# A change to a kernel

A Trainium2 kernel in Tile for eight cores. Each change is traced through the code before it is run; then its result is given, and at the end why.

## The inputs

From the reference program:

~~~python
kernel_name = 'mk_macaron_d1_jaxref_r8_862635'
~~~

The reference program's inputs, by name, type and shape, before any split over the cores:

~~~text
L0_attn_x: bfloat16 [4, 512, 128]
L0_attn_Wq: bfloat16 [128, 128]
L0_attn_Wk: bfloat16 [128, 128]
L0_attn_Wv: bfloat16 [128, 128]
L0_attn_Wo: bfloat16 [128, 128]
L0_ffn_Wqkv: bfloat16 [6, 128, 3072]
L0_ffn_q_scale: bfloat16 [6, 64]
L0_ffn_k_scale: bfloat16 [6, 64]
L0_ffn_Wo: bfloat16 [6, 1024, 128]
L0_ffn_ln_g: bfloat16 [6, 128]
L0_ffn_ln_b: bfloat16 [6, 128]
L0_ffn_W1: bfloat16 [6, 128, 682]
L0_ffn_b1: bfloat16 [6, 682]
L0_ffn_W2: bfloat16 [6, 341, 128]
L0_ffn_b2: bfloat16 [6, 128]
~~~

## The kernel

This version passes the check below.

~~~python
import numpy as np
import ml_dtypes
from concourse import bass, mybir
AF = mybir.ActivationFunctionType
OP = mybir.AluOpType
F32 = mybir.dt.float32
BF = mybir.dt.bfloat16
ACT = mybir.EngineType.Activation
RG = [list(range(8))]
DEPTH, HEADS, DH, INNER, DI = 6, 16, 64, 1024, 341
NT, HALO = 128, 32
NK = NT + HALO
DINC = [128, 128, 85]
def input_shard_spec():
    return {"L0_attn_x": ("core_a", ("core_b", "hbm"), None)}
def _tables():
    half = np.arange(0, 64, 2, dtype=np.float64)
    inv_freq = 1.0 / 10000.0 ** (half / 64)
    base = (half + 0.4 * 64) / (1.4 * 64)
    pos = np.arange(-HALO, NT, dtype=np.float64)
    ang = pos[None, :] * inv_freq[:, None]
    sc = base[:, None] ** ((pos[None, :] - 48.0) / 16.0)
    cos, sin = np.cos(ang), np.sin(ang)
    def rows(lo, hi):
        return np.concatenate([lo, hi, lo, hi], 0)
    qc = rows(cos * sc, cos * sc)
    qs = rows(-sin * sc, sin * sc)
    kc = rows(cos / sc, cos / sc)
    ks = rows(-sin / sc, sin / sc)
    return np.stack([qc, qs, kc, ks], 1)
def _bf(a):
    return np.ascontiguousarray(a).astype(ml_dtypes.bfloat16)
def _masks():
    kap = np.arange(64)
    q = np.arange(32)
    bad = ~((q[:, None] <= kap[None, :]) & (kap[None, :] <= q[:, None] + 32))
    m = np.zeros((2, 64, 128), np.float32)
    for s in range(2):
        for eo in range(2):
            for r in range(2):
                b = bad.copy()
                if s == 0 and eo == 0 and r == 0:
                    b = b | (kap[None, :] < 32)
                m[s, eo * 32:eo * 32 + 32, r * 64:r * 64 + 64] = np.where(b, -10000.0, 0.0)
    full = np.stack([m[0 if c % 4 == 0 else 1] for c in range(8)])
    return np.concatenate([full, full], 1)
def kernel(tc, ins, outs):
    nc = tc.nc
    V, S, G, T = nc.vector, nc.scalar, nc.gpsimd, nc.tensor
    pid_sp = nc.sync.partition_id()
    pid_v = nc.vector.partition_id()
    pid_g = nc.gpsimd.partition_id()
    with tc.tile_pool(name="cst", bufs=1) as cst, tc.tile_pool(name="wts", bufs=1) as wts, \
            tc.tile_pool(name="st", bufs=1) as st, tc.tile_pool(name="wk", bufs=2) as wk, \
            tc.psum_pool(name="ps", bufs=4) as ps, tc.psum_pool(name="ps2", bufs=1) as ps2:
        def pbank(b=0):
            return ps.tile([128, 512], F32, name="pb")
        S.preload_act_table_set("natural_log_exp_and_others")
        xin = cst.tile([128, 2, 128], BF, name="xin")
        nc.sync.dma_start(out=xin[:], in_=ins["L0_attn_x"].rearrange("b s h -> s b h"))
        eye = cst.tile([128, 128], BF, name="eye")
        nc.sync.dma_start(out=eye[:], in_=nc.inline_tensor(_bf(np.eye(128)), "c_eye")[:])
        cen = cst.tile([128, 128], BF, name="cen")
        nc.sync.dma_start(out=cen[:], in_=nc.inline_tensor(_bf(np.eye(128) - 1.0 / 128), "c_cen")[:])
        onesd = cst.tile([128, 128], BF, name="onesd")
        V.memset(onesd[:], 1.0 / 128)
        ones = cst.tile([128, 64], BF, name="ones")
        V.memset(ones[:], 1.0)
        flag = cst.tile([128, 1], F32, name="flag")
        fl = np.ones((8, 128, 1), np.float32)
        fl[0] = fl[4] = 0
        nc.sync.dma_start(out=flag[:], in_=nc.inline_tensor(fl, "c_flag")[bass.ds(pid_sp, 1)].rearrange("a p f -> (a p) f"))
        maskA = cst.tile([128, 128], BF, name="maskA")
        nc.sync.dma_start(out=maskA[:], in_=nc.inline_tensor(_bf(_masks()), "c_mask")[bass.ds(pid_sp, 1)].rearrange("a p f -> (a p) f"))
        eye2 = cst.tile([128, 64], BF, name="eye2")
        nc.sync.dma_start(out=eye2[:], in_=nc.inline_tensor(_bf(np.concatenate([np.eye(64)] * 2)), "c_eye2")[:])
        tab0 = cst.tile([128, 4, NK], BF, name="tab0")
        nc.sync.dma_start(out=tab0[:], in_=nc.inline_tensor(_bf(_tables()), "c_tab")[:])
        sel = np.zeros((128, 4, 8), np.float32)
        selT = np.zeros((128, 4, 128), np.float32)
        for hp in range(4):
            for e in range(2):
                sel[e * 64:e * 64 + 64, hp, 2 * hp + e] = 1
                selT[2 * hp + e, hp, e * 64:e * 64 + 64] = 1
        selt = cst.tile([128, 4, 8], BF, name="selt")
        nc.sync.dma_start(out=selt[:], in_=nc.inline_tensor(_bf(sel), "c_sel")[:])
        selTt = cst.tile([128, 4, 128], BF, name="selTt")
        nc.sync.dma_start(out=selTt[:], in_=nc.inline_tensor(_bf(selT), "c_selT")[:])
        indn = np.zeros((128, 2, 384), np.float32)
        for r in range(12):
            g, c = (r % 6) // 3, r % 3
            indn[r, g, 128 * c:128 * c + 128] = 1
        ind = cst.tile([128, 2, 384], BF, name="ind")
        nc.sync.dma_start(out=ind[:], in_=nc.inline_tensor(_bf(indn), "c_ind")[:])
        b_ln = cst.tile([128, 1], F32, name="b_ln")
        V.memset(b_ln[:], 1e-5)
        b_nrm = cst.tile([128, 1], F32, name="b_nrm")
        V.memset(b_nrm[:], 1e-24)
        b_att = cst.tile([128, 1], F32, name="b_att")
        V.memset(b_att[:], 1e-6)
        rowsd = {}
        for nm, n in (("L0_ffn_q_scale", 64), ("L0_ffn_k_scale", 64), ("L0_ffn_ln_g", 128),
                      ("L0_ffn_ln_b", 128), ("L0_ffn_b1", 2 * DI), ("L0_ffn_b2", 128)):
            t = cst.tile([DEPTH, n], BF, name="r" + nm)
            nc.scalar.dma_start(out=t[:], in_=ins[nm][:, :])
            rowsd[nm] = t
        srow = cst.tile([DEPTH, 4, 128], BF, name="srow")
        for i, nm in enumerate(("L0_ffn_q_scale", "L0_ffn_k_scale")):
            src = rowsd[nm]
            for e in range(2):
                V.tensor_copy(srow[:, 2 * i, 64 * e:64 * e + 64], src[:])
                V.tensor_copy(srow[:, 2 * i + 1, 64 * e:64 * e + 32], src[:, 32:64])
                V.tensor_copy(srow[:, 2 * i + 1, 64 * e + 32:64 * e + 64], src[:, 0:32])
        scol = cst.tile([128, 4, DEPTH], F32, name="scol")
        gcol = cst.tile([128, DEPTH], F32, name="gcol")
        bcol = cst.tile([128, DEPTH], BF, name="bcol")
        b2col = cst.tile([128, DEPTH], F32, name="b2col")
        b1col = cst.tile([128, 6, DEPTH], F32, name="b1col")
        V.memset(b1col[:], 0.0)
        pv = pbank()
        for i in range(4):
            T.matmul(pv[:, 6 * i:6 * i + 6], srow[:, i, :], eye[0:6, 0:6], start=True, stop=True)
        T.matmul(pv[:, 24:30], rowsd["L0_ffn_ln_g"][:], eye[0:6, 0:6], start=True, stop=True)
        T.matmul(pv[:, 30:36], rowsd["L0_ffn_ln_b"][:], eye[0:6, 0:6], start=True, stop=True)
        T.matmul(pv[:, 36:42], rowsd["L0_ffn_b2"][:], eye[0:6, 0:6], start=True, stop=True)
        for g in range(2):
            for c in range(3):
                o = g * DI + c * 128
                n = DINC[c]
                T.matmul(pv[0:n, 42 + 6 * (3 * g + c):48 + 6 * (3 * g + c)], rowsd["L0_ffn_b1"][:, o:o + n], eye[0:6, 0:6], start=True, stop=True)
        V.tensor_copy(scol[:], pv[:, 0:24].rearrange("p (a l) -> p a l", a=4))
        V.tensor_copy(gcol[:], pv[:, 24:30])
        V.tensor_copy(bcol[:], pv[:, 30:36])
        V.tensor_copy(b2col[:], pv[:, 36:42])
        for g in range(2):
            for c in range(3):
                n = DINC[c]
                V.tensor_copy(b1col[0:n, 3 * g + c, :], pv[0:n, 42 + 6 * (3 * g + c):48 + 6 * (3 * g + c)])
        W = {}
        def load_layer(l):
            wq = wts.tile([128, 3 * INNER], BF, name=f"wqkv{l}")
            nc.sync.dma_start(out=wq[:], in_=ins["L0_ffn_Wqkv"][l])
            wo = wts.tile([128, 8, 128], BF, name=f"wo{l}")
            nc.sync.dma_start(out=wo[:], in_=ins["L0_ffn_Wo"][l].rearrange("(a p) c -> p a c", p=128))
            w1r = wk.tile([128, 2 * DI], BF, name="w1r", bufs=1)
            nc.sync.dma_start(out=w1r[:], in_=ins["L0_ffn_W1"][l])
            w2 = wts.tile([128, 3, 128], BF, name=f"w2{l}")
            G.memset(w2[:, 2, :], 0.0)
            for c in range(3):
                nc.sync.dma_start(out=w2[0:DINC[c], c, :], in_=ins["L0_ffn_W2"][l, c * 128:c * 128 + DINC[c], :])
            W[l] = dict(wq=wq, wo=wo, w1r=w1r, w2=w2)
        def prep_layer(l):
            d = W[l]
            wq, w1r = d["wq"], d["w1r"]
            wp = wts.tile([128, 2 * INNER], BF, name=f"wp{l}")
            i4 = wq[:, 0:2 * INNER].rearrange("p (h a f) -> p h a f", a=2, f=32)
            o4 = wp[:].rearrange("p (h a f) -> p h a f", a=2, f=32)
            G.tensor_copy(o4[:, :, 0, :], i4[:, :, 1, :])
            G.tensor_copy(o4[:, :, 1, :], i4[:, :, 0, :])
            tab = wts.tile([128, 4, NK], BF, name=f"tbl{l}")
            for i in range(4):
                V.tensor_scalar(tab[:, i, :], tab0[:, i, :], scol[:, i, l:l + 1], None, OP.mult)
            w1 = wts.tile([128, 6, 128], BF, name=f"w1{l}")
            G.memset(w1[:, 2, :], 0.0)
            G.memset(w1[:, 5, :], 0.0)
            b1 = wts.tile([128, 6], F32, name=f"b1{l}")
            pb = pbank()
            for g in range(2):
                for c in range(3):
                    n, o = DINC[c], g * DI + c * 128
                    V.tensor_scalar(w1[:, 3 * g + c, 0:n], w1r[:, o:o + n], gcol[:, l:l + 1], None, OP.mult)
                    T.matmul(pb[0:n, 3 * g + c:3 * g + c + 1], w1r[:, o:o + n], bcol[:, l:l + 1], start=True, stop=True)
            V.tensor_copy(b1[:], b1col[:, :, l])
            for g in range(2):
                for c in range(3):
                    n = DINC[c]
                    V.tensor_tensor(b1[0:n, 3 * g + c:3 * g + c + 1], pb[0:n, 3 * g + c:3 * g + c + 1], b1[0:n, 3 * g + c:3 * g + c + 1], OP.add)
            b1h = wts.tile([128, 12], BF, name=f"b1h{l}")
            V.tensor_copy(b1h[:, 0:6], b1[:])
            V.tensor_tensor(b1h[:, 6:12], b1[:], b1h[:, 0:6], OP.subtract)
            pt = pbank()
            T.matmul(pt[0:12, 0:128], b1h[:], eye[:], start=True, stop=True)
            b1r = wts.tile([128, 128], BF, name=f"b1r{l}")
            G.memset(b1r[:], 0.0)
            V.tensor_copy(b1r[0:12, :], pt[0:12, 0:128])
            d.update(wp=wp, tab=tab, w1=w1, b1r=b1r)
        xT = {}
        for b in range(2):
            pt = pbank()
            T.matmul(pt[:, 0:128], xin[:, b, :], eye[:], start=True, stop=True)
            t = st.tile([128, 128], F32, name=f"xT{b}")
            V.tensor_copy(t[:], pt[:, 0:128])
            xT[b] = t
        def layernorm(b, xb, out_ap):
            pc = pbank(b)
            T.matmul(pc[:, 0:128], cen[:], xb, start=True, stop=True)
            sq = wk.tile([128, 128], BF, name="lnsq")
            S.activation(sq[:], pc[:, 0:128], AF.Square)
            pvv = pbank(b)
            T.matmul(pvv[:, 0:128], onesd[:], sq[:], start=True, stop=True)
            lv = wk.tile([128, 128], F32, name="lnv")
            S.activation(lv[:], pvv[:, 0:128], AF.Ln, bias=b_ln[:])
            rs = wk.tile([128, 128], F32, name="lnr")
            S.activation(rs[:], lv[:], AF.Exp, scale=-0.5)
            V.tensor_tensor(out_ap, pc[:, 0:128], rs[:], OP.mult)
        state = {}
        rrs = []
        for b in range(2):
            rrs.append([])
            for hf in range(2):
                t = st.tile([128, NT + NK], BF, name=f"rr{b}{hf}")
                V.memset(t[:], 0.0)
                rrs[b].append(t)
        xs_bufs, xs_turn = {}, {}
        for tag, n0 in (("xs", HALO), ("xf", 0)):
            for b in range(2):
                xs_bufs[tag, b] = []
                for i in range(2):
                    t = st.tile([128, n0 + NT + 1], BF, name=f"{tag}{b}{i}")
                    V.memset(t[:], 0.0)
                    xs_bufs[tag, b].append(t)
        def put_xs(b, x, n0, tag, mid):
            i = xs_turn[tag, b] = xs_turn.get((tag, b), 1) ^ 1
            xs = xs_bufs[tag, b][i]
            with tc.high_priority():
                G.tensor_copy(xs[0:64, n0:n0 + NT], x[0:64, :])
                G.tensor_copy(xs[64:128, n0 + 1:n0 + 1 + NT], x[64:128, :])
            return xs
        def exchange(b, xs, n0, width):
            msg = wk.tile([128, 8, width], BF, name=f"msg{width}{b}")
            lo = n0 + NT + 1 - width
            src = xs[:, lo:lo + width]
            with tc.collective(replica_groups=RG, shared_outs=[msg[:]], sems=1) as cc:
                (recv,) = cc.sems
                inc = cc.remote_dma_broadcast_einops(msg[:], src, remote_sem=recv, repeat="R p f -> S p R f")
                cc.wait_inc(recv, inc, acquire=[msg[:]])
            slot = bass.ds((pid_g + 7) % 8, 1)
            with tc.high_priority():
                if width > 1:
                    G.tensor_scalar(xs[:, 0:width - 1], msg[:, slot, 0:width - 1].rearrange("p a f -> p (a f)"), flag[:], None, OP.mult)
                G.tensor_scalar(xs[64:128, n0:n0 + 1], msg[64:128, slot, width - 1:width].rearrange("p a f -> p (a f)"), flag[64:128, :], None, OP.mult)
        def inter(gens, lag):
            t = [lag * i for i in range(len(gens))]
            live = list(range(len(gens)))
            now = 0.0
            while live:
                i = min(live, key=lambda k: t[k])
                if t[i] > now:
                    yield t[i] - now
                    now = t[i]
                try:
                    t[i] += next(gens[i])
                except StopIteration:
                    live.remove(i)
            if max(t) > now:
                yield max(t) - now
        def proj(w, off, hps, rhs, n, bank, c0):
            for i, hp in enumerate(hps):
                T.matmul(bank[:, c0 + n * i:c0 + n * i + n], w[:, off + 128 * hp:off + 128 * hp + 128], rhs, start=True, stop=True)
        def attn_half(hf, d, b, xs, qT, kT, vv, oT, hk, hsq):
            wq, wp, tab = d["wq"], d["wp"], d["tab"]
            own = xs[:, HALO:NK]
            hps = range(4 * hf, 4 * hf + 4)
            sq = wk.tile([128, 4, 2 * NT], BF, name=f"sq_{b}", bufs=1)
            def tb(i):
                return tab[:, i, HALO:NK].unsqueeze(1).to_broadcast([128, 4, NT])
            prods = []
            for s in range(2):
                pa, pb = pbank(b), pbank(b)
                proj(wq, s * INNER, hps, own, NT, pa, 0)
                proj(wp, s * INNER, hps, own, NT, pb, 0)
                qr = wk.tile([128, 4, NT], BF, name=f"qr{s}_{b}", bufs=1)
                S.copy(qr[:], pa[:].rearrange("p (a n) -> p a n", a=4))
                V.tensor_tensor(sq[:, :, s * NT:s * NT + NT], qr[:], qr[:], OP.mult)
                c = wk.tile([128, 4, NT], BF, name=f"rc{s}_{b}")
                sn = wk.tile([128, 4, NT], BF, name=f"rs{s}_{b}", bufs=1)
                V.tensor_tensor(sn[:], pb[:].rearrange("p (a n) -> p a n", a=4), tb(2 * s + 1), OP.mult)
                V.tensor_tensor(c[:], qr[:], tb(2 * s), OP.mult)
                V.tensor_tensor(c[:], c[:], sn[:], OP.add)
                prods.append(c)
                yield 2.5
            pn = pbank(b)
            for i in range(4):
                T.matmul(pn[0:8, 0:2 * NT], selt[:, i, :], sq[:, i, :], start=(i == 0), stop=(i == 3))
            for i in range(4):
                T.matmul(pn[0:8, 2 * NT:NT + NK], selt[:, i, :], hsq[:, 4 * hf + i, :], start=(i == 0), stop=(i == 3))
            lnn = wk.tile([8, NT + NK], F32, name=f"lnn_{b}", bufs=1)
            S.activation(lnn[:], pn[0:8, 0:NT + NK], AF.Ln, bias=b_nrm[0:8, :])
            rr = rrs[b][hf]
            S.activation(rr[0:8, :], lnn[:], AF.Exp, scale=-0.5)
            yield 2.0
            for (c0, n, src, dst) in ((0, NT, prods[0][:], qT[:, 4 * hf:4 * hf + 4, :]),
                                      (NT, NT, prods[1][:], kT[:, 4 * hf:4 * hf + 4, HALO:NK]),
                                      (2 * NT, HALO, hk[:, 4 * hf:4 * hf + 4, :], kT[:, 4 * hf:4 * hf + 4, 0:HALO])):
                pr = pbank(b)
                for i in range(4):
                    T.matmul(pr[:, n * i:n * i + n], selTt[:, i, :], rr[:, c0:c0 + n], start=True, stop=True)
                V.tensor_tensor(dst, src, pr[:, 0:4 * n].rearrange("p (a n) -> p a n", a=4), OP.mult)
            yield 2.0
            for eo in range(2):
                pvb = pbank(b)
                T.matmul(pvb[:], xs[:, 32 * eo:32 * eo + 128], wq[:, 2 * INNER + 512 * hf:2 * INNER + 512 * hf + 512], start=True, stop=True)
                S.copy(vv[:, eo, 512 * hf:512 * hf + 512], pvb[:])
            yield 2.0
            pS = ps2.tile([128, 2, 512], F32, name=f"pO{b}")
            for e in range(2):
                T.matmul(pS[:, e, 0:256].rearrange("p (a n) -> p a n", a=4), maskA[64 * e:64 * e + 64, :],
                         eye2[64 * e:64 * e + 64, :].unsqueeze(1).to_broadcast([64, 4, 64]), start=True, stop=True, tile_position=(64 * e, 0))
            for i, hp in enumerate(hps):
                for w in range(4):
                    r, eo = w // 2, w % 2
                    for e in range(2):
                        T.matmul(pS[64 * r:64 * r + 64, e, 64 * i + 32 * eo:64 * i + 32 * eo + 32],
                                 kT[64 * e:64 * e + 64, hp, 32 * w:32 * w + 64], qT[64 * e:64 * e + 64, hp, 32 * w:32 * w + 32],
                                 start=False, stop=True, tile_position=(64 * e, 64 * r), skip_group_check=True)
            pt = wk.tile([128, 2, 256], BF, name="pt")
            S.activation(pt[:], pS[:, :, 0:256], AF.Exp, scale=8.0)
            yield 2.0
            pO = pS
            for e in range(2):
                for r in range(2):
                    T.matmul(pO[64 * e:64 * e + 64, r, 256:512], ones[64 * r:64 * r + 64, :], pt[64 * r:64 * r + 64, e, :],
                             start=True, stop=True, tile_position=(64 * r, 64 * e))
            for i, hp in enumerate(hps):
                for eo in range(2):
                    for e in range(2):
                        for r in range(2):
                            T.matmul(pO[64 * e:64 * e + 64, r, 64 * i + 32 * eo:64 * i + 32 * eo + 32],
                                     vv[64 * r:64 * r + 64, eo, 64 * (2 * hp + e):64 * (2 * hp + e) + 64],
                                     pt[64 * r:64 * r + 64, e, 64 * i + 32 * eo:64 * i + 32 * eo + 32],
                                     start=True, stop=True, tile_position=(64 * r, 64 * e))
            ll = wk.tile([128, 2, 256], F32, name="ll")
            S.activation(ll[:], pO[:, :, 256:512], AF.Ln)
            rl = wk.tile([128, 2, 256], BF, name="rl")
            S.activation(rl[:], ll[:], AF.Exp, scale=-1.0)
            V.tensor_tensor(oT[:, 4 * hf:4 * hf + 4].rearrange("p a r n -> p r a n"),
                            pO[:, :, 0:256].rearrange("p r (a n) -> p r a n", a=4),
                            rl[:].rearrange("p r (a n) -> p r a n", a=4), OP.mult)
            yield 3.5
        def attn_layer(b, l):
            d = W[l]
            wq, wp, tab = d["wq"], d["wp"], d["tab"]
            x = state[b]
            xs = put_xs(b, x, HALO, "xs", False)
            exchange(b, xs, HALO, HALO + 1)
            yield 4.0
            own = xs[:, HALO:NK]
            qT = wk.tile([128, 8, NT], BF, name=f"qT{b}", bufs=1)
            kT = wk.tile([128, 8, NK], BF, name=f"kT{b}", bufs=1)
            vv = wk.tile([128, 2, INNER], BF, name=f"vv{b}", bufs=1)
            oT = wk.tile([128, 8, 2, 64], BF, name=f"oT{b}", bufs=1)
            ph, ph2 = pbank(b), pbank(b)
            proj(wq, INNER, range(8), xs[:, 0:HALO], HALO, ph, 0)
            proj(wp, INNER, range(8), xs[:, 0:HALO], HALO, ph2, 0)
            def tb8(i):
                return tab[:, i, 0:HALO].unsqueeze(1).to_broadcast([128, 8, HALO])
            hr = wk.tile([128, 8, HALO], BF, name=f"hr_{b}", bufs=1)
            hsq = wk.tile([128, 8, HALO], BF, name=f"hsq_{b}", bufs=1)
            hk = wk.tile([128, 8, HALO], BF, name=f"hk_{b}", bufs=1)
            hs = wk.tile([128, 8, HALO], BF, name=f"hs_{b}", bufs=1)
            S.copy(hr[:], ph[:, 0:256].rearrange("p (a n) -> p a n", a=8))
            V.tensor_tensor(hsq[:], hr[:], hr[:], OP.mult)
            V.tensor_tensor(hs[:], ph2[:, 0:256].rearrange("p (a n) -> p a n", a=8), tb8(3), OP.mult)
            V.tensor_tensor(hk[:], hr[:], tb8(2), OP.mult)
            V.tensor_tensor(hk[:], hk[:], hs[:], OP.add)
            yield 1.0
            yield from inter([attn_half(hf, d, b, xs, qT, kT, vv, oT, hk, hsq) for hf in range(2)], 4.0)
            with tc.high_priority():
                py = pbank(b)
                for hp in range(8):
                    T.matmul(py[:, 0:128], d["wo"][:, hp, :], oT[:, hp].rearrange("p r n -> p (r n)"), start=(hp == 0), stop=(hp == 7))
                xm = st.tile([128, 128], F32, name=f"xm{b}")
                V.tensor_tensor(xm[:], py[:, 0:128], x[:], OP.add)
            state[b] = xm
            yield 1.5
        def ffn_layer(b, l):
            d = W[l]
            x = state[b]
            xs = put_xs(b, x, 0, "xf", True)
            exchange(b, xs, 0, 1)
            yield 3.5
            xn = wk.tile([128, 128], BF, name="xn")
            with tc.high_priority():
                layernorm(b, xs[:, 0:NT], xn[:])
            yield 2.0
            with tc.high_priority():
                pa, pg = pbank(b), pbank(b)
                for g, pp in ((1, pg), (0, pa)):
                    T.matmul(pp[:, 0:384], d["b1r"][:], ind[:, g], start=True, stop=True)
                    for c in range(3):
                        T.matmul(pp[:, 128 * c:128 * c + 128], d["w1"][:, 3 * g + c, :], xn[:], start=False, stop=True, skip_group_check=True)
                gl = wk.tile([128, 3, 128], BF, name="gl")
                hh = wk.tile([128, 3, 128], BF, name="hh")
                with tc.high_priority(), tc.manual_schedule(engines={ACT}):
                    S.activation(gl[:], pg[:, 0:384].rearrange("p (c n) -> p c n", c=3), AF.Gelu)
                    S.preload_act_table_set("natural_log_exp_and_others")
                V.tensor_tensor(hh[:], pa[:, 0:384].rearrange("p (c n) -> p c n", c=3), gl[:], OP.mult)
            yield 2.5
            with tc.high_priority():
                py = pbank(b)
                for c in range(3):
                    T.matmul(py[:, 0:128], d["w2"][:, c, :], hh[:, c, :], start=(c == 0), stop=(c == 2))
                xo = st.tile([128, 128], F32, name=f"xo{b}")
                V.scalar_tensor_tensor(xo[:], py[:, 0:128], b2col[:, l:l + 1], x[:], OP.add, OP.add)
                state[b] = xo
            yield 1.5
        def tower(b, first):
            for l in range(DEPTH):
                yield from attn_layer(b, l)
                if first and b == 0 and l + 1 < DEPTH:
                    prep_layer(l + 1)
                yield from ffn_layer(b, l)
        def run2(mk, lag):
            for _ in inter([mk(0), mk(1)], lag):
                pass
        def start(b):
            xb = wk.tile([128, 128], BF, name="xb")
            V.tensor_copy(xb[:], xT[b][:])
            t = st.tile([128, 128], F32, name=f"xo{b}")
            layernorm(b, xb[:], t[:])
            state[b] = t
        def finish_tower(b):
            t = st.tile([128, 128], F32, name=f"xres{b}", bufs=2)
            V.scalar_tensor_tensor(t[:], state[b][:], 0.5, xT[b][:], OP.mult, OP.add)
            xT[b] = t
        load_layer(0)
        prep_layer(0)
        for l in range(1, DEPTH):
            load_layer(l)
        wqp = cst.tile([128, 16, 32], BF, name="wqp")
        wkp = cst.tile([128, 16, 32], BF, name="wkp")
        wop = cst.tile([128, 16, 32], BF, name="wop")
        wvT = cst.tile([128, 128], BF, name="wvT")
        woT = cst.tile([128, 4, 128], BF, name="woT")
        for t in (wqp, wkp, wop):
            G.memset(t[:], 0.0)
        def prep_mid():
            raw = {}
            for nm in ("q", "k", "v", "o"):
                t = cst.tile([128, 128], BF, name="raw" + nm)
                nc.sync.dma_start(out=t[:], in_=ins["L0_attn_W" + nm][:, :])
                raw[nm] = t
            for nm, dst in (("q", wqp), ("k", wkp)):
                p = pbank()
                T.matmul(p[:, 0:128], raw[nm][:], eye[:], start=True, stop=True)
                V.tensor_copy(dst[:, :, 0:8], p[:, 0:128].rearrange("p (h d) -> p h d", d=8))
            p = pbank()
            T.matmul(p[:, 0:128], raw["v"][:], eye[:], start=True, stop=True)
            V.tensor_copy(wvT[:], p[:, 0:128])
            V.tensor_copy(wop[:, :, 0:8], raw["o"][:].rearrange("p (h d) -> p h d", d=8))
            p = pbank()
            wo4 = wop[:].rearrange("p (c i) d -> p c (i d)", c=4)
            for c in range(4):
                T.matmul(p[:, 128 * c:128 * c + 128], wo4[:, c, :], eye[:], start=True, stop=True)
            V.tensor_copy(woT[:], p[:].rearrange("p (c n) -> p c n", c=4))
        def mid(b):
            xb = wk.tile([128, 128], BF, name="xb")
            V.tensor_copy(xb[:], xT[b][:])
            h1 = wk.tile([128, 128], BF, name=f"h1{b}")
            layernorm(b, xb[:], h1[:])
            yield 2.0
            hall = st.tile([128, 8, 128], BF, name=f"hall{b}")
            with tc.collective(replica_groups=RG, shared_outs=[hall[:]], sems=1) as cc:
                (recv,) = cc.sems
                inc = cc.remote_dma_broadcast_einops(hall[:], h1[:], remote_sem=recv, repeat="R p f -> S p R f")
                cc.wait_inc(recv, inc, acquire=[hall[:]])
            hk = st.tile([128, 512], BF, name=f"hk{b}")
            V.tensor_copy(hk[:].unsqueeze(1), hall[:].rearrange("p (g a) f -> p g (a f)", g=2)[:, bass.ds(pid_v // 4, 1), :])
            yield 2.0
            w4q = wqp[:].rearrange("p (c i) d -> p c (i d)", c=4)
            w4k = wkp[:].rearrange("p (c i) d -> p c (i d)", c=4)
            q4 = wk.tile([128, 4, 128], BF, name=f"q4{b}", bufs=1)
            k4 = wk.tile([128, 4, 512], BF, name="k4", tag=f"vv{b}", bufs=1)
            p = pbank(b)
            for c in range(4):
                T.matmul(p[:, 128 * c:128 * c + 128], w4q[:, c, :], h1[:], start=True, stop=True)
            V.tensor_copy(q4[:], p[:].rearrange("p (c n) -> p c n", c=4))
            for c in range(4):
                p = pbank(b)
                T.matmul(p[:], w4k[:, c, :], hk[:], start=True, stop=True)
                V.tensor_copy(k4[:, c, :], p[:])
            v4 = wk.tile([128, 4, 16, 32], BF, name=f"v4{b}", bufs=1)
            G.memset(v4[:], 0.0)
            p = pbank(b)
            for kt in range(4):
                T.matmul(p[:, 128 * kt:128 * kt + 128], hk[:, 128 * kt:128 * kt + 128], wvT[:], start=True, stop=True)
            V.tensor_copy(v4[:, :, :, 0:8], p[:].rearrange("p (k h d) -> p k h d", k=4, h=16))
            yield 2.0
            pO = ps2.tile([128, 2, 512], F32, name=f"pO{b}")
            with tc.high_priority(), tc.manual_schedule(engines={ACT}):
                for c in range(4):
                    for i in range(4):
                        p = pbank(b)
                        for kt in range(4):
                            T.matmul(p[:, 128 * kt:128 * kt + 128], k4[32 * i:32 * i + 32, c, 128 * kt:128 * kt + 128], q4[32 * i:32 * i + 32, c, :],
                                     start=True, stop=True, tile_position=(32 * i, 0))
                        sg = wk.tile([128, 4, 128], BF, name="sg")
                        S.activation(sg[:], p[:].rearrange("p (k n) -> p k n", k=4), AF.Sigmoid, scale=8.0 ** -0.5)
                        for kt in range(4):
                            T.matmul(pO[32 * i:32 * i + 32, 0, 128 * c:128 * c + 128], v4[:, kt, 4 * c + i, :], sg[:, kt, :],
                                     start=(kt == 0), stop=(kt == 3), tile_position=(0, 32 * i))
                        for kt in range(4):
                            T.matmul(pO[32 * i:32 * i + 32, 1, 128 * c:128 * c + 128], ones[:, 0:32], sg[:, kt, :],
                                     start=(kt == 0), stop=(kt == 3), tile_position=(0, 32 * i))
                ll = wk.tile([128, 512], F32, name="ll")
                S.preload_act_table_set("natural_log_exp_and_others")
                S.activation(ll[:], pO[:, 1, :], AF.Ln, bias=b_att[:])
            rl = wk.tile([128, 512], BF, name="rl")
            S.activation(rl[:], ll[:], AF.Exp, scale=-1.0)
            o4 = wk.tile([128, 4, 128], BF, name=f"o4{b}", bufs=1)
            V.tensor_tensor(o4[:].rearrange("p c n -> p (c n)"), pO[:, 0, :], rl[:], OP.mult)
            py = pbank(b)
            for c in range(4):
                T.matmul(py[:, 0:128], woT[:, c, :], o4[:, c, :], start=(c == 0), stop=(c == 3))
            t = st.tile([128, 128], F32, name=f"xres{b}", bufs=2)
            V.tensor_tensor(t[:], py[:, 0:128], xT[b][:], OP.add)
            xT[b] = t
            yield 2.0
        def whole(b):
            start(b)
            yield from tower(b, True)
            finish_tower(b)
            if b == 0:
                prep_mid()
            yield 2.0
            yield from mid(b)
            start(b)
            yield from tower(b, False)
            finish_tower(b)
            yield 2.0
        with tc.manual_schedule(engines={ACT, mybir.EngineType.PE, mybir.EngineType.DVE}):
            run2(whole, 14.0)
        fin = wk.tile([128, 2, 128], BF, name="fin")
        for b in range(2):
            xb = wk.tile([128, 128], BF, name="xb")
            V.tensor_copy(xb[:], xT[b][:])
            p = pbank()
            T.matmul(p[:, 0:128], xb[:], eye[:], start=True, stop=True)
            V.tensor_copy(fin[:, b, :], p[:, 0:128])
        fall = wk.tile([128, 8, 2, 128], BF, name="fall", tag="vv0", bufs=1)
        with tc.collective(replica_groups=RG, shared_outs=[fall[:]], sems=1) as cc:
            (recv,) = cc.sems
            inc = cc.remote_dma_broadcast_einops(fall[:], fin[:], remote_sem=recv, repeat="R p b f -> S p R b f")
            cc.wait_inc(recv, inc, acquire=[fall[:]])
        for r in range(8):
            g, j = r // 4, r % 4
            eng = nc.sync if r % 2 == 0 else nc.scalar
            eng.dma_start(out=outs[0][2 * g:2 * g + 2, 128 * j:128 * j + 128, :].rearrange("b s h -> s b h"), in_=fall[:, r, :, :])
~~~

## The check

Each version is built for the chip and then run in the instruction-level simulator with its race detector on. The run must end, and the outputs must be finite and agree with the reference within bounds. A version can fail by a data race, a semaphore race, a deadlock, NaN or inf, wrong values, a read of memory that it has not written, or a refusal by the build. The simulator fills memory that was never written with NaN and refuses most reads of bytes that still belong to an earlier tile. Tile gives a tile its slot at its first write; tiles of one tag take their slots in the order in which the code first writes them, while other ready work may be reordered; a deadlock over slots is found when the kernel is built.

## Change 1, to the kernel above

~~~diff
--- before.py
+++ after.py
@@ -11,6 +11,8 @@
 NT, HALO = 128, 32
 NK = NT + HALO
 DINC = [128, 128, 85]
+D_X, D_H, D_Q, D_K, D_N1, D_V, D_N2, D_S, D_F, D_O, D_L, D_G, D_W = 3.2, 0.8, 0.9, 2.2, 0.4, 1.8, 2.3, 1.9, 3.8, 1.3, 2.2, 3.6, 0.9
+D_LAG, D_OFF = 3.0, 16.0
 def input_shard_spec():
     return {"L0_attn_x": ("core_a", ("core_b", "hbm"), None)}
 def _tables():
@@ -264,21 +266,24 @@
             sq = wk.tile([128, 4, 2 * NT], BF, name=f"sq_{b}", bufs=1)
             def tb(i):
                 return tab[:, i, HALO:NK].unsqueeze(1).to_broadcast([128, 4, NT])
-            prods = []
+            prods, parts = [], []
             for s in range(2):
                 pa, pb = pbank(b), pbank(b)
                 proj(wq, s * INNER, hps, own, NT, pa, 0)
                 proj(wp, s * INNER, hps, own, NT, pb, 0)
-                qr = wk.tile([128, 4, NT], BF, name=f"qr{s}_{b}", bufs=1)
+                qr = wk.tile([128, 4, NT], BF, name=f"qr{s}_{b}", bufs=2)
                 S.copy(qr[:], pa[:].rearrange("p (a n) -> p a n", a=4))
-                V.tensor_tensor(sq[:, :, s * NT:s * NT + NT], qr[:], qr[:], OP.mult)
                 c = wk.tile([128, 4, NT], BF, name=f"rc{s}_{b}")
                 sn = wk.tile([128, 4, NT], BF, name=f"rs{s}_{b}", bufs=1)
                 V.tensor_tensor(sn[:], pb[:].rearrange("p (a n) -> p a n", a=4), tb(2 * s + 1), OP.mult)
+                V.tensor_tensor(sq[:, :, s * NT:s * NT + NT], qr[:], qr[:], OP.mult)
+                parts.append((qr, c, sn))
+                prods.append(c)
+                yield (D_Q, D_K)[s]
+            def rotate(s):
+                qr, c, sn = parts[s]
                 V.tensor_tensor(c[:], qr[:], tb(2 * s), OP.mult)
                 V.tensor_tensor(c[:], c[:], sn[:], OP.add)
-                prods.append(c)
-                yield 2.5
             pn = pbank(b)
             for i in range(4):
                 T.matmul(pn[0:8, 0:2 * NT], selt[:, i, :], sq[:, i, :], start=(i == 0), stop=(i == 3))
@@ -288,7 +293,14 @@
             S.activation(lnn[:], pn[0:8, 0:NT + NK], AF.Ln, bias=b_nrm[0:8, :])
             rr = rrs[b][hf]
             S.activation(rr[0:8, :], lnn[:], AF.Exp, scale=-0.5)
-            yield 2.0
+            rotate(0)
+            yield D_N1
+            for eo in range(2):
+                pvb = pbank(b)
+                T.matmul(pvb[:], xs[:, 32 * eo:32 * eo + 128], wq[:, 2 * INNER + 512 * hf:2 * INNER + 512 * hf + 512], start=True, stop=True)
+                S.copy(vv[:, eo, 512 * hf:512 * hf + 512], pvb[:])
+            rotate(1)
+            yield D_V
             for (c0, n, src, dst) in ((0, NT, prods[0][:], qT[:, 4 * hf:4 * hf + 4, :]),
                                       (NT, NT, prods[1][:], kT[:, 4 * hf:4 * hf + 4, HALO:NK]),
                                       (2 * NT, HALO, hk[:, 4 * hf:4 * hf + 4, :], kT[:, 4 * hf:4 * hf + 4, 0:HALO])):
@@ -296,12 +308,7 @@
                 for i in range(4):
                     T.matmul(pr[:, n * i:n * i + n], selTt[:, i, :], rr[:, c0:c0 + n], start=True, stop=True)
                 V.tensor_tensor(dst, src, pr[:, 0:4 * n].rearrange("p (a n) -> p a n", a=4), OP.mult)
-            yield 2.0
-            for eo in range(2):
-                pvb = pbank(b)
-                T.matmul(pvb[:], xs[:, 32 * eo:32 * eo + 128], wq[:, 2 * INNER + 512 * hf:2 * INNER + 512 * hf + 512], start=True, stop=True)
-                S.copy(vv[:, eo, 512 * hf:512 * hf + 512], pvb[:])
-            yield 2.0
+            yield D_N2
             pS = ps2.tile([128, 2, 512], F32, name=f"pO{b}")
             for e in range(2):
                 T.matmul(pS[:, e, 0:256].rearrange("p (a n) -> p a n", a=4), maskA[64 * e:64 * e + 64, :],
@@ -315,7 +322,7 @@
                                  start=False, stop=True, tile_position=(64 * e, 64 * r), skip_group_check=True)
             pt = wk.tile([128, 2, 256], BF, name="pt")
             S.activation(pt[:], pS[:, :, 0:256], AF.Exp, scale=8.0)
-            yield 2.0
+            yield D_S
             pO = pS
             for e in range(2):
                 for r in range(2):
@@ -336,14 +343,14 @@
             V.tensor_tensor(oT[:, 4 * hf:4 * hf + 4].rearrange("p a r n -> p r a n"),
                             pO[:, :, 0:256].rearrange("p r (a n) -> p r a n", a=4),
                             rl[:].rearrange("p r (a n) -> p r a n", a=4), OP.mult)
-            yield 3.5
+            yield D_F
         def attn_layer(b, l):
             d = W[l]
             wq, wp, tab = d["wq"], d["wp"], d["tab"]
             x = state[b]
             xs = put_xs(b, x, HALO, "xs", False)
             exchange(b, xs, HALO, HALO + 1)
-            yield 4.0
+            yield D_X
             own = xs[:, HALO:NK]
             qT = wk.tile([128, 8, NT], BF, name=f"qT{b}", bufs=1)
             kT = wk.tile([128, 8, NK], BF, name=f"kT{b}", bufs=1)
@@ -363,8 +370,8 @@
             V.tensor_tensor(hs[:], ph2[:, 0:256].rearrange("p (a n) -> p a n", a=8), tb8(3), OP.mult)
             V.tensor_tensor(hk[:], hr[:], tb8(2), OP.mult)
             V.tensor_tensor(hk[:], hk[:], hs[:], OP.add)
-            yield 1.0
-            yield from inter([attn_half(hf, d, b, xs, qT, kT, vv, oT, hk, hsq) for hf in range(2)], 4.0)
+            yield D_H
+            yield from inter([attn_half(hf, d, b, xs, qT, kT, vv, oT, hk, hsq) for hf in range(2)], D_LAG)
             with tc.high_priority():
                 py = pbank(b)
                 for hp in range(8):
@@ -372,17 +379,17 @@
                 xm = st.tile([128, 128], F32, name=f"xm{b}")
                 V.tensor_tensor(xm[:], py[:, 0:128], x[:], OP.add)
             state[b] = xm
-            yield 1.5
+            yield D_O
         def ffn_layer(b, l):
             d = W[l]
             x = state[b]
             xs = put_xs(b, x, 0, "xf", True)
             exchange(b, xs, 0, 1)
-            yield 3.5
+            yield D_X
             xn = wk.tile([128, 128], BF, name="xn")
             with tc.high_priority():
                 layernorm(b, xs[:, 0:NT], xn[:])
-            yield 2.0
+            yield D_L
             with tc.high_priority():
                 pa, pg = pbank(b), pbank(b)
                 for g, pp in ((1, pg), (0, pa)):
@@ -395,7 +402,7 @@
                     S.activation(gl[:], pg[:, 0:384].rearrange("p (c n) -> p c n", c=3), AF.Gelu)
                     S.preload_act_table_set("natural_log_exp_and_others")
                 V.tensor_tensor(hh[:], pa[:, 0:384].rearrange("p (c n) -> p c n", c=3), gl[:], OP.mult)
-            yield 2.5
+            yield D_G
             with tc.high_priority():
                 py = pbank(b)
                 for c in range(3):
@@ -403,7 +410,7 @@
                 xo = st.tile([128, 128], F32, name=f"xo{b}")
                 V.scalar_tensor_tensor(xo[:], py[:, 0:128], b2col[:, l:l + 1], x[:], OP.add, OP.add)
                 state[b] = xo
-            yield 1.5
+            yield D_W
         def tower(b, first):
             for l in range(DEPTH):
                 yield from attn_layer(b, l)
@@ -469,7 +476,7 @@
             yield 2.0
             w4q = wqp[:].rearrange("p (c i) d -> p c (i d)", c=4)
             w4k = wkp[:].rearrange("p (c i) d -> p c (i d)", c=4)
-            q4 = wk.tile([128, 4, 128], BF, name=f"q4{b}", bufs=1)
+            q4 = wk.tile([128, 4, 128], BF, name="q4", tag=f"qT{b}", bufs=1)
             k4 = wk.tile([128, 4, 512], BF, name="k4", tag=f"vv{b}", bufs=1)
             p = pbank(b)
             for c in range(4):
@@ -479,7 +486,7 @@
                 p = pbank(b)
                 T.matmul(p[:], w4k[:, c, :], hk[:], start=True, stop=True)
                 V.tensor_copy(k4[:, c, :], p[:])
-            v4 = wk.tile([128, 4, 16, 32], BF, name=f"v4{b}", bufs=1)
+            v4 = wk.tile([128, 4, 16, 32], BF, name="v4", tag=f"kT{b}", bufs=1)
             G.memset(v4[:], 0.0)
             p = pbank(b)
             for kt in range(4):
@@ -487,27 +494,28 @@
             V.tensor_copy(v4[:, :, :, 0:8], p[:].rearrange("p (k h d) -> p k h d", k=4, h=16))
             yield 2.0
             pO = ps2.tile([128, 2, 512], F32, name=f"pO{b}")
-            with tc.high_priority(), tc.manual_schedule(engines={ACT}):
-                for c in range(4):
-                    for i in range(4):
-                        p = pbank(b)
-                        for kt in range(4):
-                            T.matmul(p[:, 128 * kt:128 * kt + 128], k4[32 * i:32 * i + 32, c, 128 * kt:128 * kt + 128], q4[32 * i:32 * i + 32, c, :],
-                                     start=True, stop=True, tile_position=(32 * i, 0))
-                        sg = wk.tile([128, 4, 128], BF, name="sg")
-                        S.activation(sg[:], p[:].rearrange("p (k n) -> p k n", k=4), AF.Sigmoid, scale=8.0 ** -0.5)
-                        for kt in range(4):
-                            T.matmul(pO[32 * i:32 * i + 32, 0, 128 * c:128 * c + 128], v4[:, kt, 4 * c + i, :], sg[:, kt, :],
-                                     start=(kt == 0), stop=(kt == 3), tile_position=(0, 32 * i))
-                        for kt in range(4):
-                            T.matmul(pO[32 * i:32 * i + 32, 1, 128 * c:128 * c + 128], ones[:, 0:32], sg[:, kt, :],
-                                     start=(kt == 0), stop=(kt == 3), tile_position=(0, 32 * i))
-                ll = wk.tile([128, 512], F32, name="ll")
-                S.preload_act_table_set("natural_log_exp_and_others")
-                S.activation(ll[:], pO[:, 1, :], AF.Ln, bias=b_att[:])
+            for c in range(4):
+                for i in range(4):
+                    p = pbank(b)
+                    for kt in range(4):
+                        T.matmul(p[:, 128 * kt:128 * kt + 128], k4[32 * i:32 * i + 32, c, 128 * kt:128 * kt + 128], q4[32 * i:32 * i + 32, c, :],
+                                 start=True, stop=True, tile_position=(32 * i, 0))
+                    sg = wk.tile([128, 4, 128], BF, name="sg")
+                    S.activation(sg[:], p[:].rearrange("p (k n) -> p k n", k=4), AF.Sigmoid, scale=8.0 ** -0.5)
+                    for kt in range(4):
+                        T.matmul(pO[32 * i:32 * i + 32, 0, 128 * c:128 * c + 128], v4[:, kt, 4 * c + i, :], sg[:, kt, :],
+                                 start=(kt == 0), stop=(kt == 3), tile_position=(0, 32 * i))
+                    for kt in range(4):
+                        T.matmul(pO[32 * i:32 * i + 32, 1, 128 * c:128 * c + 128], ones[:, 0:32], sg[:, kt, :],
+                                 start=(kt == 0), stop=(kt == 3), tile_position=(0, 32 * i))
+                if c % 2 == 1:
+                    S.preload_act_table_set("natural_log_exp_and_others")
+                    yield 8.0
+            ll = wk.tile([128, 512], F32, name="ll")
+            S.activation(ll[:], pO[:, 1, :], AF.Ln, bias=b_att[:])
             rl = wk.tile([128, 512], BF, name="rl")
             S.activation(rl[:], ll[:], AF.Exp, scale=-1.0)
-            o4 = wk.tile([128, 4, 128], BF, name=f"o4{b}", bufs=1)
+            o4 = wk.tile([128, 4, 128], BF, name="o4", tag=f"oT{b}", bufs=1)
             V.tensor_tensor(o4[:].rearrange("p c n -> p (c n)"), pO[:, 0, :], rl[:], OP.mult)
             py = pbank(b)
             for c in range(4):
@@ -529,7 +537,7 @@
             finish_tower(b)
             yield 2.0
         with tc.manual_schedule(engines={ACT, mybir.EngineType.PE, mybir.EngineType.DVE}):
-            run2(whole, 14.0)
+            run2(whole, D_OFF)
         fin = wk.tile([128, 2, 128], BF, name="fin")
         for b in range(2):
             xb = wk.tile([128, 128], BF, name="xb")
~~~

### Trace

1. Hunks in order.
 - Constants: thirteen `D_` names, plus `D_LAG = 3.0` and `D_OFF = 16.0`.
 - `attn_half`, projections: tag `qr{s}_{b}` goes from one slot to two. `sn` is written before `sq`. The two instructions that finish `c` move into `rotate(s)`. The yield becomes 0.9, then 2.2.
 - After the norm: `rotate(0)`, yield 0.4, the value projection with its `vv` copies, `rotate(1)`, yield 1.8. The old value block after the `pr` loop goes. Yields become 2.3, 1.9 and 3.8.
 - `attn_layer` and `ffn_layer`: yields become constants, and the half lag goes from 4.0 to 3.0.
 - `mid`: `q4`, `v4`, `o4` take tags `qT{b}`, `kT{b}`, `oT{b}`. The sigmoid loop loses its inner manual block and gains a table preload and a yield after c = 1 and c = 3.
 - `run2` takes offset 16.0.

2. Constants. The left side has 13 names: X, H, Q, K, N1, V, N2, S, F, O, L, G, W. The right side has 13 values, ending 2.2, 3.6, 0.9. The unpacking matches. `parts` is made beside `prods`, and `rotate` reads it only after both trips of the `s` loop have appended.

3. Space, per partition. `qr` adds 1024 bytes on each of four tags: +4096. Separate `q4`, `v4` and `o4` go for two batches: −2 × (1024 + 4096 + 1024) = −12288. `kT` is 8 × 160 × 2 = 2560 bytes, and its slot grows to the 4096 of `v4`: +3072 for two. `qT` and `oT` are 2048 bytes and already cover the 1024-byte newcomers. The net is −5120 bytes, so space shrinks. PSUM stays at four `pb` banks and two two-bank `pO` tiles, which is eight.

4. Order of the two halves, run through `inter` with `t = [0, 3.0]`.
 - h0 runs s = 0 at 0 and yields 0.9; it runs s = 1 at 0.9 and yields 2.2, so `t[0] = 3.1`.
 - Now `min(live, key=lambda k: t[k])` compares 3.1 with 3.0 and picks h1. h1's s = 0 section is therefore written before h0's norm section.
 - Then h0 norm at 3.1, h0 values at 3.5, h1 s = 1 at 3.9, h0 `pr` at 5.3, h1 norm at 6.1, h1 values at 6.5, h0 scores at 7.6, h1 `pr` at 8.3, h0 output at 9.5, h1 scores at 10.6, h1 output at 12.5.
 The outer `inter` can insert the other batch between these, but cannot swap the two halves.

5. Which tiles cross from h0's s = 0 to a reader at 3.1? `qr0`, `rs0` and `sq`. `qr0` has `bufs=2`, so h1's copy gets a second slot while h0's is held. `rc0` takes the pool's `bufs=2`, and h0's last reader at 5.3 precedes h1's first write at 6.1. On a later layer, the earlier halves' readers are already behind in code order. These two tags close.

6. `sq_{b}` has one slot. h1's first `sq` write at 3.0 is before h0's `pn` matmuls at 3.1, the last readers of h0's `sq`. Does that block? Those readers are on TensorE. They need h0's `sq`, complete since 0.9, and a `pb` bank. h1's `pa` is freed by `S.copy(qr[:], ...)`, and h1's `pb` by the `sn` product, now placed ahead of `sq`. Even if both h1 banks stayed held, two more banks exist for `pn`. This tag alone makes VectorE wait for TensorE, which can advance.

7. `rs{s}_{b}` keeps `bufs=1`. h0 writes `rs0` at time 0. Its last reader is now `V.tensor_tensor(c[:], c[:], sn[:], OP.add)` inside `rotate(0)`, called after the `Exp` into `rr` at 3.1. h1's first write, `V.tensor_tensor(sn[:], pb[:]..., tb(2 * s + 1), OP.mult)`, is at 3.0 on the same tag `rs0_0`. That write can get the slot only after h0's add has finished.

8. May h0's add run ahead of h1's write? Both are VectorE instructions. The whole run is inside `with tc.manual_schedule(engines={ACT, mybir.EngineType.PE, mybir.EngineType.DVE})`, whose set includes VectorE. Its body is not printed; read by its name and its use around the hand-timed generators, it keeps the written order of those engines. The Trainium skill's PSUM page states that VectorE's queue is strict FIFO, so an instruction placed behind the blocked write cannot pass it. h1's write waits for the slot, the slot waits for h0's add, and the add stands behind h1's write. TensorE or ScalarE progress cannot break that cycle.

9. Was this possible before? In the old text the add followed `sn` at once in the same trip, before any yield, so one slot was free before h1 began. The change extends the lifetime over two yields without another slot. For s = 1 the same pattern is checked: h0's `rotate(1)` is at 3.5 and h1's `rs1` write at 3.9, so that tag closes. The fault is in s = 0 alone, by 0.1 of schedule time.

10. Values moved. `vv` is now first written at 3.5 and read at 9.5. It still takes all of `wq`'s 512 columns per half. `prods` holds `c`, which `rotate(0)` and `rotate(1)` complete before the `pr` loop reads it. The arithmetic agrees.

11. `pt` has two slots across both batches. h0 holds it from 7.6 to 9.5, h1 from 10.6 to 12.5, so each batch holds at most one. `pO{b}` likewise: h0's output section at 9.5 precedes h1's scores at 10.6.

12. `mid`. `q4`, `v4` and `o4` come after that batch's first tower has read its last `qT`, `kT` and `oT`, and are read before its second tower's first writes. `v4` is cleared by `G.memset(v4[:], 0.0)` before use, so its padding columns hold zeros in the reused slot. At each new yield no `pb` or `sg` tile has a reader outstanding; only `pO{b}`, `k4`, `q4`, `v4` live on, under per-batch tags. `ll` is allocated after the last yield.

13. Weighing. The `rs0_{b}` cycle is met in the first attention layer of batch 0, with an order fixed by the constants, and would be found when slots are assigned. The only doubt is whether `manual_schedule` binds VectorE to written order. Nothing else found competes, so the forecast is a deadlock over the `rs0` slot at build.

Verdict before the run: it deadlocks (chance of passing: 11 in 100).

### Result

The version deadlocked.

~~~text
concourse.bass_interp.DeadlockException: Deadlock detected!
Tile w1r_302 (needed by I-303, InstDMACopy from kernel.py::148) is waiting for a slot of tag 'w1r' (without tag= or offset=, a tile's tag is its name) of pool 'wk' (bufs=1); all of that tag's slots are held by w1r_291.
Tile rs0_0_454 (needed by I-455, InstTensorTensor from kernel.py::278) is waiting for a slot of tag 'rs0_0' (without tag= or offset=, a tile's tag is its name) of pool 'wk' (bufs=1); all of that tag's slots are held by rs0_0_421.
Tile pb_507 (needed by I-508, InstMatmult from kernel.py::309) is waiting for a slot of tag 'pb' (without tag= or offset=, a tile's tag is its name) of pool 'ps' (bufs=4); all of that tag's slots are held by pb_442, pb_480, pb_495, pb_501.
If the tiles on a line above must be live at the same time, raise bufs= for their tag or give some of them another tag.
Core 0, ins I-314, InstDMACopy from kernel.py::148 deadlocked waiting for instruction I-303, InstDMACopy from kernel.py::148 to start in instruction I-314
Core 0, ins I-325, InstDMACopy from kernel.py::148 deadlocked waiting for instruction I-314, InstDMACopy from kernel.py::148 to start in instruction I-325
Core 0, ins I-456, InstTensorTensor from kernel.py::279 deadlocked waiting for instruction I-455, InstTensorTensor from kernel.py::278 to start in instruction I-456
Core 0, ins I-469, InstTensorTensor from kernel.py::285 deadlocked waiting for instruction I-456, InstTensorTensor from kernel.py::279 to start in instruction I-469
Core 0, ins I-470, InstTensorTensor from kernel.py::286 deadlocked waiting for instruction I-469, InstTensorTensor from kernel.py::285 to complete in instruction I-470
Core 0, ins I-477, InstTensorTensor from kernel.py::285 deadlocked waiting for instruction I-470, InstTensorTensor from kernel.py::286 to start in instruction I-477
[cut]
~~~

## Trying a fix

Steps 7 and 8 found this fault: `rs0_0_454` (I-455, line 278) waits for `rs0_0_421`, freed behind it by `rotate(0)` at lines 285 and 286. A lag above 3.1 supplies the missing order; unlike another `rs` slot, it also puts `sq_{b}`'s rewrite after `pn`'s reads.

~~~diff
--- before.py
+++ after.py
@@ -13,5 +13,5 @@
 DINC = [128, 128, 85]
 D_X, D_H, D_Q, D_K, D_N1, D_V, D_N2, D_S, D_F, D_O, D_L, D_G, D_W = 3.2, 0.8, 0.9, 2.2, 0.4, 1.8, 2.3, 1.9, 3.8, 1.3, 2.2, 3.6, 0.9
-D_LAG, D_OFF = 3.0, 16.0
+D_LAG, D_OFF = 3.2, 16.0
 def input_shard_spec():
     return {"L0_attn_x": ("core_a", ("core_b", "hbm"), None)}
~~~

The first half reaches its norm and `rotate(0)` at 3.1, before the second half's writes of `rs0` and `sq` at 3.2. `rotate(1)` at 3.5 precedes the `rs1` write at 4.1, and the output at 9.5 precedes the scores at 10.8. No space is added. The batches interleave differently, and a fault in `mid`, where tags are shared and yields added, may have been hidden; no such cycle is visible, so passing is likely. Chance of passing: 87 in 100.

The patched version passed the check.

The run confirms that a lag of 3.2 removes the deadlock; the patched version was not run on a chip. The patch cures the fault by order, leaving one `rs0` slot. It gives up writing half 1's s = 0 projections ahead of half 0's norm. The order rests on 0.1 of schedule time: a new `D_Q`, `D_K` or `D_LAG` can reopen the cycle. Giving `sn` `bufs=2` is another place to mend, and `sq` has one slot too.

## Why change 1 failed

The rule comes from the message and the code: under `manual_schedule` the written order binds VectorE, so with every slot of a tag held, a first write placed ahead of the release it needs, on the same engine, can never start. In the earlier passing kernel one `rs` slot was safe because the add that frees it stood in the same trip, before any yield.

On a chip. The build stops while the instructions are being ordered, so no program exists and nothing reaches a chip.

The trace in hindsight. Steps 4, 7 and 8 decided it, and they hold. In step 12, "only" leaves out `xT[b]`, which is also read after the new yields, but its tag `xres{b}` is per batch and nothing turns on it.

Step 8 rested on a reading of the unprinted `manual_schedule`; the message settles it by chaining VectorE instructions in written order. Its strict-FIFO support describes the chip's queue, whereas this wait arose while the build ordered instructions. Step 13's one doubt is thereby closed. Step 9's finding that `rs1` closes is consistent with the message, which lists no such tag.

Step 6 looked at `sq_{b}` without a section of the other batch between 3.0 and 3.1; the patched version puts that write at 3.2, after `pn`'s matmuls, so the question no longer arises. The trace foresaw neither the `pb` nor the `w1r` line. Both are likely consequences of the stalled VectorE order, and the patched version passed with their slot counts unchanged.

To carry over. When a tile's last reader is moved past a yield between interleaved generators under a manual schedule, recompute the section order from the yield values and lag. Check that the next generator's first write of the same tag does not come before that reader while all slots are held, if the reader is on the same engine or waits, through other engines, for something behind that write.
